# A change to a kernel

A Trainium2 kernel in raw Bass. Each change is traced through the code before it is run; then its result is given, and at the end why.

## The inputs

The reference program's inputs, by name, type and shape:

~~~text
x: float32 [1250, 512]
src: int32 [20000]
dst: int32 [20000]
L0_gnn_W1: float32 [512, 1024]
L0_gnn_att_src1: float32 [4, 256]
L0_gnn_att_dst1: float32 [4, 256]
L0_gnn_b1: float32 [1024]
L0_gnn_W2: float32 [1024, 1024]
L0_gnn_att_src2: float32 [4, 256]
L0_gnn_att_dst2: float32 [4, 256]
L0_gnn_b2: float32 [1024]
L0_gnn_fcW: float32 [1024, 512]
L0_gnn_fcb: float32 [512]
L0_ffn_gate_w: float32 [8, 512]
L0_ffn_gate_b: float32 [8]
L0_ffn_w1: float32 [8, 512, 2048]
L0_ffn_b1: float32 [8, 2048]
L0_ffn_w2: float32 [8, 2048, 512]
L0_ffn_b2: float32 [8, 512]
~~~

## The kernel

This version passes the check below. Parts that the changes do not touch are left out, as marked.

~~~python
import numpy as np
from contextlib import ExitStack
import concourse.bass as bass
from concourse import mybir
from concourse.bass import ds
N, E = 1250, 20000
D, HEADS, HID, C1 = 512, 4, 256, 1024
NE, TOPK, FF = 8, 2, 2048
CAP = int(1.2 * N / NE)
SLOPE, EPS_LN, EPS_SM = 0.2, 1e-5, 1e-16
P = 125
NT = N // P
HALF = 5 * P
HX = HID + 1
FCB = (7, 0, 1)
CE = 125
NCH = E // CE
CR = NCH // 2
GC = 4
NG = NCH // GC
# ... lines 21 to 24 left out
PARTS = 3 * NE
BIG = 2.0 ** 64
BATCHES = ((0, 5), (5, 8), (8, NT))
NO_SLOT = SLOTS
# ... lines 29 to 35 stand in the diff
SIDES = 8 * HEADS + 2
def program(nc, x, src, dst, W1, as1, ad1, b1, W2, as2, ad2, b2, fcW, fcb,
            gate_w, gate_b, w1, mb1, w2, mb2, out):
    dt, ALU, ACT, AX = mybir.dt, mybir.AluOpType, mybir.ActivationFunctionType, mybir.AxisListType
    f32, bf16, f16, i32, i16 = dt.float32, dt.bfloat16, dt.float16, dt.int32, dt.int16
    xg = nc.dram_tensor("xg", [SLOTS, ROW], f32, kind="Internal").ap()
    with ExitStack() as ctx:
        def sb(name, shape, d=f32):
            return ctx.enter_context(nc.sbuf_tensor(name, shape, d))
        def sem(name):
            return ctx.enter_context(nc.semaphore(name))
        areaA = sb("areaA", [128, NT * HEADS * HX])
        areaB = sb("areaB", [128, KC * N])
        areaC = sb("areaC", [128, NT * N])
        areaW = sb("areaW", [128, KC * C1])
        def view(area, at, n, d=f32):
            size = {f32: 1, i32: 1}.get(d, 2)
            cols = -(-n // size)
            v = area[:, at:at + cols]
            return (v if d == f32 else v.bitcast(d))[:, 0:n], at + cols
        a = 0
# ... lines 57 to 71 stand in the diff
        edgeF = edgeF.rearrange("p (g n) -> p g n", g=4)
        hx = areaA[:, :].rearrange("p (t h c) -> p t h c", t=NT, h=HEADS)
        W1s = areaB[:, 0:KD * C1].rearrange("p (k c) -> p k c", k=KD)
        xnT = areaB[:, KD * C1:KD * C1 + KD * N].rearrange("p (k n) -> p k n", k=KD)
        featT = areaB[:, :].rearrange("p (k n) -> p k n", k=KC)
        att2 = areaB[:, 6 * N:6 * N + 2 * C1].rearrange("p (a c) -> p a c", a=2)
        CT, _ = view(areaC, 0, NT * N, i16)
        mask, _ = view(areaC, NT * N // 2, NT * N, bf16)
        CT = CT.rearrange("p (t n) -> p t n", t=NT)
        mask = mask.rearrange("p (t n) -> p t n", t=NT)
# ... lines 82 to 108 left out
        W2s = areaW[:, :].rearrange("p (k c) -> p k c", k=KC)
        fcWs = areaW[:, 0:KC * D].rearrange("p (k c) -> p k c", k=KC)
        WSZ = KD * FF
        w1s = [v[:, 0:WSZ].rearrange("p (k c) -> p k c", k=KD) for v in (areaA, areaB)]
        w2s = [v[:, 0:WSZ].rearrange("p (k c) -> p k c", k=FM) for v in (areaW, areaC)]
        hT = areaC[:, WSZ:WSZ + FM * CAPP].rearrange("p (m n) -> p m n", m=FM)
        xring = areaA[:, WSZ:WSZ + 2 * D].rearrange("p (b d) -> p b d", b=2)
# ... lines 116 to 122 stand in the diff
        osum = work[:, (4 + RING) * HALF:(4 + RING) * HALF + 5 * HX].rearrange("p (t c) -> p t c", t=5)
        a = 4 * C1
        gmm, a = view(work, a, 2)
        gdiag, a = view(work, a, 2 * NG)
        gup, a = view(work, a, NG)
        gdn, a = view(work, a, NG)
        hit, a = view(work, a, NG)
        hit2, a = view(work, a, NG)
        hitv, a = view(work, a, 2 * NG)
# ... lines 132 to 135 left out
        junkb = work[:, (4 + RING) * HALF:(4 + RING) * HALF + N].bitcast(bf16).rearrange("p (b n) -> p b n", b=2)
# ... lines 137 to 151 left out
        def sm(n, d=f32):
            nonlocal s
            v, s = view(small, s, n, d)
            return v
        wa = [sm(KD * 8).rearrange("p (k r) -> p k r", k=KD), sm(KC * 8).rearrange("p (k r) -> p k r", k=KC)]
        asd = sm(NT * 8).rearrange("p (t r) -> p t r", t=NT)
        as02 = sm(NT * 4).rearrange("p (t r) -> p t r", t=NT)
        mx = sm(NT * 4).rearrange("p (t r) -> p t r", t=NT)
        mlk = sm(NT * 4).rearrange("p (t r) -> p t r", t=NT)
# ... lines 161 to 166 stand in the diff
        rsum = sm(10).rearrange("p (t r) -> p t r", t=2)
        b1cols = sm(128)
        vcols = sm(48)
        gwT = sm(KD * NE).rearrange("p (k e) -> p k e", k=KD)
        gb_bc = sm(NE)
        ones = sm(128)
        tlo = sm(1)
        thi = sm(1)
        bnd = sm(4)
        tri10 = sm(NT)
        bndI = sm(3 * NT, i32)
# ... lines 178 to 193 left out
        PS = ctx.enter_context(nc.psum_tensor("PS", [128, 8 * 512], f32))
        def bank(b, n=512, p=128, at=0):
            return PS[0:p, 512 * b + at:512 * b + at + n]
        (l_edge, l_grp, l_x, l_W1, l_att0, l_att1, l_W2, l_fcW, l_v1, l_v2, l_v3, l_fcb, l_gb, l_zero,
         l_outs) = [sem("l_" + n) for n in
                    "edge grp x W1 att0 att1 W2 fcW v1 v2 v3 fcb gb zero outs".split()]
        l_xr = [sem("l_x0"), sem("l_x1")]
        (pool_const, edge_f, grp_f, edge_T, edge_cols, g_bc, g_cols, g_rows, g_ready, v_T, v_cols) = [
            sem(n) for n in ("pool_const edge_f grp_f edge_T edge_cols g_bc g_cols g_rows g_ready v_T v_cols").split()]
        var_eps, std, xn_ready, xn_T, xnT_ready = [sem(n) for n in "var_eps std xn_ready xn_T xnT_ready".split()]
        oh_ready, oh_free, c_done, ctmp_ready, mask_ready, c_T, ct_ready = [
            sem(n) for n in "oh_ready oh_free c_done ctmp_ready mask_ready c_T ct_ready".split()]
        watt_ready, watt_used, wa_ready = [sem(n) for n in "watt_ready watt_used wa_ready".split()]
        rows_mm, rows_ready, cols_T, cols_ready, mbc, m_tile, h_mm, h_ready, r_cols, r_T, rowsR_ready = [
            sem(n) for n in
            "rows_mm rows_ready cols_T cols_ready mbc m_tile h_mm h_ready r_cols r_T rowsR_ready".split()]
        sel_cur, sel_used, side_mm, side_out, low_ready, top_ready, exp_ready, p_ready, p_used, sums, o_dve, \
            o_act, o_norm = [sem(n) for n in
                             "sel_cur sel_used side_mm side_out low_ready top_ready exp_ready p_ready p_used "
                             "sums o_dve o_act o_norm".split()]
        fc_mm, x2b, x2_ready, xr_used = [sem(n) for n in "fc_mm x2b x2_ready xr_used".split()]
        var2, std2, xn2_ready, xn2_T, xn2T_ready, lg_mm, lg_sub, lg_exp = [
            sem(n) for n in "var2 std2 xn2_ready xn2_T xn2T_ready lg_mm lg_sub lg_exp".split()]
        routed, rt_T, rt_rows, cnt_mm, cnt_used, slots_ready, scat = [
            sem(n) for n in "routed rt_T rt_rows cnt_mm cnt_used slots_ready scat".split()]
        w1_in = [sem("w1_in0"), sem("w1_in1")]
        w2_in = [sem("w2_in0"), sem("w2_in1")]
        xr_in = [sem("xr_in0"), sem("xr_in1")]
        xg_T, xgT_ready, up_mm, up_ready, dn_mm, y_ready, y_T, er_ready = [
            sem(n) for n in "xg_T xgT_ready up_mm up_ready dn_mm y_ready y_T er_ready".split()]
        er_out = sem("er_out")
        er_in = [sem("er_in0"), sem("er_in1")]
# ... lines 226 to 233 stand in the diff
            def __init__(self, eng, sm_):
                self.eng, self.sem, self.n = eng, sm_, 0
            def link(self, ins):
                ins.then_inc(self.sem, 1)
                self.n = self.n + 1
                self.eng.wait_ge(self.sem, self.n)
        def settle(eng):
            eng.sem_inc(settled, 1)
        block = ctx.enter_context(nc.Block())
        @block.sync
        def _(sp):
            sp.dma_start(edgeI[0:CR, 0:2, :], src.rearrange("(r p k) -> p r k", r=2, p=CR)).then_inc(l_edge, 16)
            sp.dma_start(edgeI[0:CR, 2:4, :], dst.rearrange("(r p k) -> p r k", r=2, p=CR)).then_inc(l_edge, 16)
            sp.dma_start(grpI[0:NG, :], dst.rearrange("(g k) -> g k", g=NG)).then_inc(l_grp, 16)
            sp.dma_start(xs[0:P, :, :], x.rearrange("(t p) d -> p t d", p=P)).then_inc(l_x, 16)
            sp.dma_start(W1s[:, :, :], W1.rearrange("(k p) c -> p k c", p=128)).then_inc(l_W1, 16)
# ... lines 250 to 255 left out
            sp.wait_ge(zeros_ready, 1)
            sp.dma_start(xg[0:12 * 124, :].rearrange("(p t) d -> p t d", t=12),
                         zrow[0:124, :].unsqueeze(1).to_broadcast([124, 12, ROW])).then_inc(l_zero, 16)
            sp.dma_start(xg[12 * 124:SLOTS, :], zrow[0:SLOTS - 12 * 124, :]).then_inc(l_zero, 16)
# ... lines 260 to 263 left out
            sp.wait_ge(sums, 5 * 2 * 2 * HEADS)
# ... lines 265 to 279 left out
            def load_rows(e, par):
                sp.dma_start(xr[0:TS, par, :, :],
                             xg[ds(e * CAPP, CAPP), :].rearrange("(t p) d -> p t d", p=TS)).then_inc(xr_in[par], 16)
# ... lines 283 to 285 left out
            with sp.Fori(0, NE // 2 - 1) as q:
                for par in range(2):
# ... lines 288 to 294 left out
                    sp.dma_start(w1s[par][:, :, :], w1_v[ds(e + 2, 1)].rearrange("a p k c -> p (a k) c")).then_inc(w1_in[par], 16)
                    sp.wait_ge(dn_mm, 4 * e + 4)
                    sp.dma_start(w2s[par][:, :, :], w2_v[ds(e + 2, 1)].rearrange("a p k c -> p (a k) c")).then_inc(w2_in[par], 16)
        @block.gpsimd
        def _(pool):
            st = Steps(pool, pool_step)
            g = nc.gpsimd
# ... lines 302 to 307 stand in the diff
            g.iota(thi[0:NT, :], pattern=[[0, 1]], base=P - 1, channel_multiplier=P,
                   allow_small_or_imprecise_dtypes=True).then_inc(pool_const, 1)
            g.iota(gup[0:NT, :], pattern=[[1, NG]], base=1, channel_multiplier=0,
                   allow_small_or_imprecise_dtypes=True).then_inc(pool_const, 1)
            g.iota(gdn[0:NT, :], pattern=[[-1, NG]], base=NG, channel_multiplier=0,
                   allow_small_or_imprecise_dtypes=True).then_inc(pool_const, 1)
            st.link(g.memset(tri10[0:NT, :], 1.0))
            g.affine_select(out=tri10[0:NT, :], in_=tri10[0:NT, :], compare_op=ALU.is_gt, fill=0.0, base=0,
                            pattern=[[1, NT]], channel_multiplier=-1).then_inc(pool_const, 1)
            g.iota(iotaN[:, :], pattern=[[1, N]], base=0, channel_multiplier=0,
# ... lines 318 to 329 stand in the diff
            g.iota(eiota[:, :], pattern=[[1, NE]], base=0, channel_multiplier=0,
                   allow_small_or_imprecise_dtypes=True).then_inc(pool_const, 1)
            st.link(g.memset(lowE[:, :, :], 1.0))
            g.affine_select(out=lowE[:, :, :], in_=lowE[:, :, :], compare_op=ALU.is_gt, fill=0.0, base=0,
                            pattern=[[1, NE], [-1, NE]], channel_multiplier=0).then_inc(pool_const, 1)
            st.link(g.memset(lowP[:, :], 1.0))
            g.affine_select(out=lowP[:, :], in_=lowP[:, :], compare_op=ALU.is_gt, fill=0.0, base=0,
                            pattern=[[-1, P]], channel_multiplier=1).then_inc(pool_const, 1)
            st.link(g.memset(sel[:, :, :], 0.0))
            g.affine_select(out=sel[:, :, :], in_=sel[:, :, :], compare_op=ALU.not_equal, fill=1.0, base=0,
# ... lines 340 to 348 stand in the diff
            g.memset(hx[:, :, :, HID:HX], 1.0).then_inc(pool_const, 1)
            def select_head(l, h):
                pool.wait_ge(sel_used, h + l * (HEADS + 1) + 1)
                for i in range(2):
                    ins = g.tensor_copy(selcur[:, i, :], sel[:, ds(h + 4 * i, 1), :].rearrange("p a n -> p (a n)"))
                    ins.then_inc(sel_cur, 1)
# ... lines 355 to 361 stand in the diff
            select_head(0, 0)
            pool.wait_ge(h_mm, 2 * NT)
            for i, av in enumerate((as2, ad2)):
                pool.dma_start(att2[:, i, :], av.rearrange("(a h) c -> a (h c)", a=1).to_broadcast([128, C1]))\
# ... lines 366 to 379 left out
            for t in range(NT):
                pool.wait_ge(l_xr[t % 2], 16 * (t // 2 + 1))
                g.tensor_tensor(out=x2[0:P, t, :], in0=xring[0:P, t % 2, :], in1=fcb_bc[0:P, :],
                                op=ALU.add).then_inc(xr_used, 1)
            g.iota(xn2[0:P, :, D:D + 1], pattern=[[-P, NT], [0, 1]], base=N, channel_multiplier=-1,
                   allow_small_or_imprecise_dtypes=True).then_inc(pool_const, 1)
            pool.wait_ge(l_zero, 32)
# ... lines 387 to 396 left out
            def add_rows(e, par, first):
# ... lines 398 to 401 left out
                for t in range(2):
                    g.indirect_dma_start(out=er[0:TS, par, t, :], out_offset=None, in_=out,
                                         in_offset=bass.IndirectOffsetOnAxis(ap=idxI[0:TS, par, t:t + 1], axis=0),
                                         bounds_check=N - 1, oob_is_err=False).then_inc(er_in[par], 16)
                pool.wait_ge(er_ready, e * KD + KD)
                settle(pool)
                for t in range(2):
                    g.indirect_dma_start(out=out, out_offset=bass.IndirectOffsetOnAxis(ap=idxI[0:TS, par, t:t + 1], axis=0),
                                         in_=er[0:TS, par, t, :], in_offset=None,
                                         bounds_check=N - 1, oob_is_err=False).then_inc(er_out, 16)
            add_rows(0, 0, True)
            add_rows(1, 1, False)
            with pool.Fori(1, NE // 2) as q:
                for par in range(2):
                    add_rows(q * 2 + par, par, False)
            pool.wait_ge(er_out, 32 * NE)
# ... lines 418 to 423 stand in the diff
            for t in range(NT):
                sc.activation(xs[0:P, t, :], xs[0:P, t, :], ACT.Identity, bias=nmean[0:P, t:t + 1]).then_inc(xc_ready, 1)
# ... lines 426 to 455 stand in the diff
                    n = 2 * NT * l_ + 2 * t + c
                    act.wait_ge(h_mm, n + 1)
                    if n == 0:
# ... lines 459 to 469 stand in the diff
                for q in range(3):
                    n = (500, 500, 250)[q]
                    sc.activation(rowsR[:, 500 * q:500 * q + n], bank(q, n, 8), ACT.Copy).then_inc(rowsR_ready, 1)
                h_out(l, NT - 1, 0)
                bcol = vcols[:, 32 + 8 * l:40 + 8 * l]
                def side(n, kind, half, h, base=SIDE):
                    act.wait_ge(side_mm, n + 1)
                    settle(act)
# ... lines 478 to 486 left out
                def sums_out(b, u, first):
                    if not first:
                        act.wait_ge(side_mm, s0 + 4 * u)
                    for it in (1, 3):
                        act.wait_ge(sums, b * 5 - 4 + it)
                        sc.activation(osum[0:P, it, :], bank(it, HX, P), ACT.Copy).then_inc(o_act, 1)
                def half_body(h, half, first, second=False):
                    u = 2 * h + half
                    b = 2 * HEADS * l + u
                    act.wait_ge(side_out, s0 + (2 if first else 4 if second else 4 * u - 2))
                    for j in range(NT + 1):
                        if j < NT:
# ... lines 499 to 504 left out
                            settle(act)
                            sc.activation(pring[0:P, j % RING, :], rbc[half][1][0:P, :], ACT.Identity,
                                          bias=as02[0:P, j, ds(h, 1)]).then_inc(low_ready, 1)
                        if j >= 1:
                            act.wait_ge(top_ready, b * NT + j)
                            sc.activation(pring[0:P, (j - 1) % RING, :], pring[0:P, (j - 1) % RING, :],
                                          ACT.Exp).then_inc(exp_ready, 1)
                        if j == 2 and not first:
                            sums_out(b, u, second)
# ... lines 514 to 525 stand in the diff
                half_body(0, 0, True)
                half_body(0, 1, False, True)
                with act.Fori(1, HEADS) as h:
                    half_body(h, 0, False)
                    half_body(h, 1, False)
                sums_out(2 * HEADS * (l + 1), 2 * HEADS, False)
                if l == 0:
                    h_out(1, 0, 0)
# ... lines 534 to 537 left out
            for t in range(NT):
                act.wait_ge(var2, t + 1)
                sc.activation(sd[0:P, t:t + 1], sd[0:P, t:t + 1], ACT.Sqrt).then_inc(std2, 1)
                if t >= 1:
                    tokens_T_out = t - 1
                    act.wait_ge(xn2_T, t)
                    sc.activation(xn2T[:, (t - 1) % 2, :, :],
                                  bank(2 + (t - 1) % 2, KD * P).rearrange("p (k n) -> p k n", k=KD),
                                  ACT.Copy).then_inc(xn2T_ready, 1)
            act.wait_ge(xn2_T, NT)
            sc.activation(xn2T[:, (NT - 1) % 2, :, :],
                          bank(2 + (NT - 1) % 2, KD * P).rearrange("p (k n) -> p k n", k=KD),
                          ACT.Copy).then_inc(xn2T_ready, 1)
            act.wait_ge(lg_sub, 1)
            sc.activation(prob[0:P, :, :], prob[0:P, :, :], ACT.Exp).then_inc(lg_exp, 1)
            act.wait_ge(rt_T, 1)
            for q in range(3):
                n = (500, 500, 250)[q]
                sc.activation(wmT[0:PARTS, 500 * q:500 * q + n], bank(q, n, PARTS), ACT.Copy).then_inc(rt_rows, 1)
            for k in range(2):
                act.wait_ge(rt_T, 2 + k)
                for q in range(3):
                    n = (500, 500, 250)[q]
                    sc.activation(ohT[0:PARTS, k, 500 * q:500 * q + n], bank(3 * (1 - k) + q, n, PARTS),
                                  ACT.Copy).then_inc(rt_rows, 1)
            def expert(e, par):
                for q in range(2):
                    act.wait_ge(xg_T, 2 * e + q + 1)
                    sc.activation(xgT[:, par, 2 * q:2 * q + 2, :],
                                  bank(q, 2 * CAPP).rearrange("p (k n) -> p k n", k=2), ACT.Copy).then_inc(xgT_ready, 1)
                for m in range(FM):
                    act.wait_ge(up_mm, e * FM + m + 1)
                    settle(act)
                    sc.activation(hT[:, m, :], bank(2 + m % 2, CAPP), ACT.Gelu,
                                  bias=b1cols[:, ds(e * FM + m, 1)]).then_inc(up_ready, 1)
# ... lines 573 to 576 left out
        def _(dve):
            v = nc.vector
            st = Steps(dve, dve_step)
            v.memset(wideI[:, :], 0.0).then_inc(wide_ready, 1)
            dve.wait_ge(wide_ready, 1)
            dve.wait_ge(pool_const, CONST["ones"])
            v.tensor_copy(wideI[:, N - P:N - P + 128], identF[:, :]).then_inc(wide_ready, 1)
            v.tensor_copy(identB[:, :], identF[:, :]).then_inc(wide_ready, 1)
            dve.wait_ge(l_grp, 16)
            st.link(v.tensor_copy(grpF[0:NG, :], grpI[0:NG, :]))
            dve.wait_ge(l_edge, 32)
            v.tensor_copy(edgeF[0:CR, :, :], edgeI[0:CR, :, :]).then_inc(edge_f, 1)
            v.tensor_reduce(out=gmm[0:NG, 0:1], in_=grpF[0:NG, :], axis=AX.X, op=ALU.min)
            st.link(v.tensor_reduce(out=gmm[0:NG, 1:2], in_=grpF[0:NG, :], axis=AX.X, op=ALU.max))
            dve.wait_ge(pool_const, CONST["gdn"])
# ... lines 592 to 597 stand in the diff
            st.link(v.tensor_scalar(hit2[0:NT, :], bank(1, NG, NT, NG), tlo[0:NT, :], None, ALU.is_ge))
            st.link(v.tensor_tensor(out=hit[0:NT, :], in0=hit[0:NT, :], in1=hit2[0:NT, :], op=ALU.mult))
            v.tensor_tensor(out=hitv[0:NT, 0, :], in0=hit[0:NT, :], in1=gup[0:NT, :], op=ALU.mult)
            st.link(v.tensor_tensor(out=hitv[0:NT, 1, :], in0=hit[0:NT, :], in1=gdn[0:NT, :], op=ALU.mult))
            v.tensor_reduce(out=bnd[0:NT, 1:2], in_=hitv[0:NT, 0, :], axis=AX.X, op=ALU.max)
            st.link(v.tensor_reduce(out=bnd[0:NT, 0:1], in_=hitv[0:NT, 1, :], axis=AX.X, op=ALU.max))
            v.tensor_scalar(bnd[0:NT, 0:1], bnd[0:NT, 0:1], -1.0, float(NG), ALU.mult, ALU.add)
# ... lines 605 to 608 left out
            v.tensor_tensor(out=bnd[0:NT, 2:3], in0=bnd[0:NT, 1:2], in1=bnd[0:NT, 0:1],
                            op=ALU.subtract).then_inc(g_rows, 1)
            dve.wait_ge(g_rows, 2)
            v.tensor_copy(bndI[0:1, 0:2 * NT], bank(1, 2 * NT, 1, 256))
            v.tensor_scalar(bndI[0:1, 2 * NT:3 * NT], bank(1, NT, 1, 256 + 2 * NT), float(NG * NT), None,
                            ALU.add).then_inc(g_ready, 1)
            dve.wait_ge(pool_const, CONST["iotaN"])
            dve.wait_ge(g_ready, 1)
            def onehots(t):
                lo = dve.value_load(bndI[0:1, ds(t, 1)], min_val=0, max_val=NG * NT)
                hi = dve.value_load(bndI[0:1, ds(t + NT, 1)], min_val=1, max_val=NG * NT)
                shift = dve.value_load(bndI[0:1, ds(t + 2 * NT, 1)], min_val=0, max_val=NG * NT + NG)
                with dve.Fori(lo, hi) as r:
# ... lines 622 to 645 stand in the diff
            dve.wait_ge(l_x, 16)
            for t in range(NT):
                ins = v.bn_stats(out=stat[0:P, t, :], in_=xs[0:P, t, :])
            st.link(ins)
# ... lines 650 to 652 left out
            v.tensor_scalar(sd[0:P, :], mv[0:P, :, 1], EPS_LN, None, ALU.add).then_inc(var_eps, 1)
            v.tensor_scalar(nmean[0:P, :], mv[0:P, :, 0], -1.0, None, ALU.mult)
            dve.wait_ge(v_T, 3)
            v.tensor_copy(b1cols[:, :], bank(6, 128)).then_inc(v_cols, 1)
            v.tensor_copy(vcols[:, :], bank(6, 48, 128, 128)).then_inc(v_cols, 1)
            v.tensor_copy(gwT[:, :, :], bank(6, KD * NE, 128, 256).rearrange("p (k e) -> p k e", k=KD)).then_inc(v_cols, 1)
# ... lines 659 to 671 stand in the diff
                st.link(v.tensor_copy(asd[0:P, :, :], bank(6, 8 * NT, P).rearrange("p (t r) -> p t r", t=NT)))
# ... lines 673 to 688 stand in the diff
                ad = asd[0:P, :, 4:8]
                st.link(v.tensor_tensor(out=mx[0:P, :, :], in0=mx[0:P, :, :], in1=ad, op=ALU.add))
                st.link(v.tensor_scalar(mlk[0:P, :, :], mx[0:P, :, :], SLOPE, None, ALU.mult))
                st.link(v.tensor_tensor(out=mx[0:P, :, :], in0=mx[0:P, :, :], in1=mlk[0:P, :, :], op=ALU.max))
                v.tensor_scalar(mlk[0:P, :, :], ad, SLOPE, None, ALU.mult)
                st.link(v.tensor_tensor(out=rr[0:P, :, 0:4], in0=ad, in1=mx[0:P, :, :], op=ALU.subtract))
                v.tensor_tensor(out=rr[0:P, :, 4:8], in0=mlk[0:P, :, :], in1=mx[0:P, :, :],
                                op=ALU.subtract).then_inc(r_cols, 1)
                s0 = SIDES * l
                def weights(b, j, half):
                    dve.wait_ge(exp_ready, b * NT + j + 1)
                    p = pring[0:P, j % RING, :]
                    v.tensor_tensor(out=p, in0=p, in1=CT[0:P, j, HALF * half:HALF * half + HALF],
                                    op=ALU.mult).then_inc(p_ready, 1)
# ... lines 703 to 708 left out
                def divide(b):
                    dve.wait_ge(o_dve, 3 * b)
                    dve.wait_ge(o_act, 2 * b)
                    v.tensor_scalar(rsum[0:P, 0, :], osum[0:P, :, HID], EPS_SM, None, ALU.add).then_inc(s_eps, 1)
# ... lines 713 to 715 left out
                    v.tensor_tensor(out=osum[0:P, :, 0:HID], in0=osum[0:P, :, 0:HID],
                                    in1=rsum[0:P, 1, :].unsqueeze(2).to_broadcast([P, 5, HID]), op=ALU.mult).then_inc(o_norm, 1)
                def half_body(h, half, first, second=False):
                    u = 2 * h + half
                    b = 2 * HEADS * l + u
                    dve.wait_ge(side_out, s0 + (2 if first else 4 if second else 4 * u - 2))
                    for j in range(NT + 1):
                        if j < NT:
                            dve.wait_ge(low_ready, b * NT + j + 1)
                            p = pring[0:P, j % RING, :]
                            v.scalar_tensor_tensor(out=p, in0=rbc[half][0][0:P, :], scalar=asd[0:P, j, ds(h, 1)], in1=p,
                                                   op0=ALU.add, op1=ALU.max).then_inc(top_ready, 1)
# ... lines 728 to 745 left out
            for t in range(NT):
# ... lines 747 to 751 left out
                v.tensor_scalar(sd[0:P, t:t + 1], mv[0:P, t, 1:2], EPS_LN, None, ALU.add).then_inc(var2, 1)
                dve.wait_ge(std2, t + 1)
                st.link(v.reciprocal(rstd[0:P, t:t + 1], sd[0:P, t:t + 1]))
                v.tensor_scalar(xn2[0:P, t, 0:D], x2[0:P, t, :], mv[0:P, t, 0:1], rstd[0:P, t:t + 1],
                                ALU.subtract, ALU.mult).then_inc(xn2_ready, 1)
# ... lines 757 to 766 left out
            v.tensor_tensor(out=pr, in0=pr, in1=over_experts(red[0:P, :]), op=ALU.subtract).then_inc(lg_sub, 1)
# ... lines 768 to 775 left out
            dve.wait_ge(pool_const, CONST["lowP"])
# ... lines 777 to 805 left out
            dve.wait_ge(pool_const, CONST["number"])
# ... lines 807 to 809 left out
            def slots(t0, t1):
# ... lines 811 to 819 left out
                v.tensor_scalar(slotI[0:P, :, t0:t1], c[0], float(NO_SLOT), None, ALU.add).then_inc(slots_ready, 1)
# ... lines 821 to 838 left out
            def expert(e, par, q, first):
                dve.wait_ge(xr_in[par], q * 16 + 16)
                last = xr[0:TS, par, :, :]
                v.tensor_scalar(idxI[0:TS, par, :], last[:, :, D], -1.0, float(N), ALU.mult, ALU.add).then_inc(idx_ready, 1)
                v.tensor_scalar(gate[0:TS, 2, :], last[:, :, D + 3], eiota[0:TS, ds(e, 1)], None,
                                ALU.is_equal).then_inc(meta_step, 1)
                dve.wait_ge(meta_step, 3 * e + 1)
                v.tensor_scalar(gate[0:TS, 3, :], gate[0:TS, 2, :], 0.0, None, ALU.is_equal)
                v.tensor_tensor(out=gate[0:TS, 2, :], in0=gate[0:TS, 2, :], in1=last[:, :, D + 1], op=ALU.mult).then_inc(meta_step, 1)
                dve.wait_ge(meta_step, 3 * e + 2)
                v.tensor_tensor(out=gate[0:TS, 3, :], in0=gate[0:TS, 3, :], in1=last[:, :, D + 2], op=ALU.mult).then_inc(meta_step, 1)
                dve.wait_ge(meta_step, 3 * e + 3)
                v.tensor_tensor(out=gate[0:TS, par, :], in0=gate[0:TS, 2, :], in1=gate[0:TS, 3, :],
                                op=ALU.add).then_inc(gate_ready, 1)
                for d in range(KD):
# ... lines 854 to 856 left out
                    v.tensor_scalar(yT[:, d % 2, :], bank(4 + d % 2, CAPP), vcols[:, ds(e * KD + d, 1)], None,
                                    ALU.add).then_inc(y_ready, 1)
# ... lines 859 to 877 left out
        def _(pe):
            te = nc.tensor
            pe.sem_inc(oh_free, GC)
            pe.sem_inc(sel_used, 1)
            pe.wait_ge(pool_const, CONST["ones"])
# ... lines 883 to 891 left out
            pe.wait_ge(pool_const, CONST["tri10"])
# ... lines 893 to 900 left out
            pe.wait_ge(wide_ready, 3)
            pe.wait_ge(g_ready, 1)
            pe.wait_ge(edge_cols, 1)
            COLS = ((0, 512), (512, 1024), (1024, N))
            def counts(t, par, first):
                if not first:
                    pe.wait_ge(ctmp_ready, t - 1)
                lo = pe.value_load(bndI[0:1, ds(t, 1)], min_val=0, max_val=NG * NT)
                hi = pe.value_load(bndI[0:1, ds(t + NT, 1)], min_val=1, max_val=NG * NT)
                for c, (a0, a1) in enumerate(COLS):
                    te.matmul(bank(3 * par + c, a1 - a0, P), identB[0:P, 0:P],
                              wideI[0:P, ds(N - P - t * P + a0, a1 - a0)], start=True, stop=False)
                with pe.Fori(lo, hi) as r:
# ... lines 914 to 919 stand in the diff
                        ins.then_inc(oh_free, 1)
                for c in range(3):
                    ins = te.matmul(bank(3 * par + c, 1, P), wideI[0:P, 0:P], wideI[0:P, 0:1], start=False, stop=True)
                ins.then_inc(c_done, 1)
            def counts_T(t, par, first=False):
                pe.wait_ge(ctmp_ready, t + 1)
                for q in range(3):
                    if q == 2:
                        pe.wait_ge(ct_ready, 3 * t + 1)
                    elif q == 0 and not first:
                        pe.wait_ge(ct_ready, 3 * t)
# ... lines 931 to 933 left out
                    ins.then_inc(c_T, 1)
# ... lines 935 to 954 left out
            with pe.Fori(1, NT // 2) as q:
# ... lines 956 to 958 left out
            counts_T(NT - 1, 1)
            def layer(l):
                K = (KD, KC)[l]
# ... lines 962 to 968 stand in the diff
                    pe.wait_ge(side_out, SIDES)
                def h_part(l_, t, c):
                    n = 2 * NT * l_ + 2 * t + c
                    if n >= 2:
                        pe.wait_ge(h_ready, n - 1)
                    Kh, Fh, Wh = (KD, KC)[l_], (xnT, featT)[l_], (W1s, W2s)[l_]
                    for k in range(Kh):
                        ins = te.matmul(bank(7 - c, 512, P), Fh[:, k, P * t:P * t + P], Wh[:, k, 512 * c:512 * c + 512],
# ... lines 977 to 989 stand in the diff
                def spread(h):
                    if h >= 2:
                        pe.wait_ge(m_tile, (HEADS * l + h - 1) * NT)
                    for c, (a0, a1) in enumerate(COLS):
                        ins = te.matmul(bank(3 * (h % 2) + c, a1 - a0, P), sel[:, h, :], rowsA[:, a0:a1], start=True, stop=True)
                    ins.then_inc(mbc, 1)
# ... lines 996 to 1002 stand in the diff
                        spread(2)
                    if t == (5, 4)[l]:
                        spread(3)
# ... lines 1006 to 1009 left out
                h_part(l, NT - 1, 0)
# ... lines 1011 to 1025 left out
                def heads_sel(h):
                    pe.wait_ge(sel_cur, 2 * (h + 1) + 2 * (HEADS + 1) * l)
                def half_body(h, half, first, second=False):
                    u = 2 * h + half
                    b = 2 * HEADS * l + u
                    for j in range(NT):
# ... lines 1032 to 1045 left out
                        if j in (1, 3):
# ... lines 1047 to 1050 left out
                            if half == 0 and j == 3:
                                pe.wait_ge(side_mm, n + 1)
                                pe.sem_inc(sel_used, 1)
# ... lines 1054 to 1062 left out
                pe.wait_ge(h_ready, 2 * NT * (l + 1))
                half_body(0, 0, True)
                half_body(0, 1, False, True)
                with pe.Fori(1, HEADS) as h:
                    half_body(h, 0, False)
                    half_body(h, 1, False)
                pe.wait_ge(side_mm, s0 + 8 * HEADS)
# ... lines 1070 to 1076 stand in the diff
                    pe.wait_ge(l_fcW, 16)
                    fc(0)
                pe.wait_ge(o_norm, 2 * HEADS * (l + 1))
                side(s0 + 8 * HEADS, 2, 1)
                pe.wait_ge(o_dve, 3 * 2 * HEADS * (l + 1))
                side(s0 + 8 * HEADS + 1, 3, 1, True, 1536)
                if l == 0:
                    pe.wait_ge(side_out, s0 + 8 * HEADS + 1)
# ... lines 1085 to 1195 left out
~~~

## The check

Each version is built for the chip and then run in the instruction-level simulator with its race detector on. The run must end, and the outputs must be finite and agree with the reference within bounds. A version can fail by a data race, a semaphore race, a deadlock, NaN or inf, wrong values, a read of memory that it has not written, or a refusal by the build. The simulator fills memory that was never written with NaN and refuses most reads of bytes that still belong to an earlier tile.

## Change 1, to the kernel above

~~~diff
--- before.py
+++ after.py
@@ -29,7 +29,9 @@
 FM = FF // 128
 KD = D // 128
 KC = C1 // 128
-MASKED = -1e30
+MASKED = 1e30
+ACT_CHUNKS = (1, 2, 3)
+ATTS = 5
 RING = 5
 SMALL = 1700
 SIDE = 5 * 512
@@ -57,15 +59,19 @@
         wideI, a = view(areaA, a, 2 * N - P, bf16)
         iotaN, a = view(areaA, a, N, f16)
         edgeT, a = view(areaA, a, 2 * NCH)
+        ohA, a = view(areaA, a, GC * 126, f16)
+        negD, a = view(areaA, a, NCH)
         ohS, a = view(areaA, a, GC * N, bf16)
         ohD, a = view(areaA, a, GC * 126, bf16)
         ctmp, a = view(areaA, a, 2 * N)
-        edgeI, a = view(areaA, a, 4 * CE, i32)
-        edgeF, a = view(areaA, a, 4 * CE)
-        grpI, a = view(areaA, a, GC * CE, i32)
-        grpF, a = view(areaA, a, GC * CE)
         assert a <= NT * HEADS * HX
+        a = 0
+        edgeI, a = view(areaB, KD * C1, 4 * CE, i32)
+        edgeF, a = view(areaB, a, 4 * CE)
+        grpI, a = view(areaB, a, GC * CE, i32)
+        grpF, a = view(areaB, a, GC * CE)
         ohS = ohS.rearrange("p (g n) -> p g n", g=GC)
+        ohA = ohA.rearrange("p (g n) -> p g n", g=GC)
         ohD = ohD.rearrange("p (g n) -> p g n", g=GC)
         ctmp = ctmp.rearrange("p (g n) -> p g n", g=2)
         edgeI = edgeI.rearrange("p (g n) -> p g n", g=4)
@@ -116,7 +122,7 @@
         xgT = areaB[:, WSZ:WSZ + 2 * KD * CAPP].rearrange("p (b k n) -> p b k n", b=2, k=KD)
         work = sb("work", [128, (4 + RING) * HALF + 5 * HX + 512])
         att_bc = work[:, 0:2 * C1].rearrange("p (a c) -> p a c", a=2)
-        watt = work[:, 2 * C1:4 * C1].rearrange("p (a c) -> p a c", a=2)
+        watt = work[:, 2 * C1:(2 + ATTS) * C1].rearrange("p (a c) -> p a c", a=ATTS)
         ring = work[:, 0:(4 + RING) * HALF].rearrange("p (r n) -> p r n", r=4 + RING)
         rbc = [[ring[:, 0], ring[:, 1]], [ring[:, 2], ring[:, 3]]]
         pring = ring[:, 4:4 + RING]
@@ -161,6 +167,7 @@
         rr = sm(NT * 8).rearrange("p (t r) -> p t r", t=NT)
         stat = sm(NT * 6).rearrange("p (t r) -> p t r", t=NT)
         nmean = sm(NT)
+        maskedC = sm(1)
         mv = sm(NT * 2).rearrange("p (t r) -> p t r", t=NT)
         sd = sm(NT)
         rstd = sm(NT)
@@ -226,8 +233,8 @@
         er_zero, idx_ready, meta_step, gate_ready, s_eps, s_inv = [
             sem(n) for n in "er_zero idx_ready meta_step gate_ready s_eps s_inv".split()]
         settled = sem("settled")
-        zeros_ready, wide_ready, ln_ready, xc_ready = [
-            sem(n) for n in "zeros_ready wide_ready ln_ready xc_ready".split()]
+        zeros_ready, wide_ready, ln_ready, xc_ready, oha_ready, ohd_ready = [
+            sem(n) for n in "zeros_ready wide_ready ln_ready xc_ready oha_ready ohd_ready".split()]
         CONST = {n: i + 1 for i, n in enumerate("ones tlo thi gup gdn tri10 iotaN eiota lowE lowP sel hx number".split())}
         dve_step, act_step, pool_step = sem("dve_step"), sem("act_step"), sem("pool_step")
         class Steps:
@@ -302,6 +309,7 @@
             st.link(g.memset(identF[:], 0.0))
             st.link(g.affine_select(out=identF[:], in_=identF[:], compare_op=ALU.not_equal, fill=1.0, base=0,
                                     pattern=[[-1, 128]], channel_multiplier=1))
+            g.memset(maskedC[:], MASKED)
             g.memset(ones[:], 1.0).then_inc(pool_const, 1)
             g.iota(tlo[0:NT, :], pattern=[[0, 1]], base=0, channel_multiplier=P,
                    allow_small_or_imprecise_dtypes=True).then_inc(pool_const, 1)
@@ -318,12 +326,6 @@
                    allow_small_or_imprecise_dtypes=True).then_inc(pool_const, 1)
             pool.wait_ge(pool_const, CONST["iotaN"])
             g.memset(zrow[:, :], 0.0).then_inc(zeros_ready, 1)
-            def product1(k, i):
-                pool.wait_ge(watt_used, 2 * k + i + 1)
-                settle(pool)
-                g.tensor_tensor(out=watt[:, i, :], in0=W1s[:, ds(k, 1), :].rearrange("p a n -> p (a n)"),
-                                in1=att_bc[:, i, :], op=ALU.mult).then_inc(watt_ready, 1)
-            pool.sem_inc(watt_used, 2)
             for i, av in enumerate((as1, ad1)):
                 pool.dma_start(att_bc[:, i, :], av.rearrange("(a h) c -> a (h c)", a=1).to_broadcast([128, C1]))\
                     .then_inc(l_att0, 16)
@@ -340,9 +342,13 @@
                             pattern=[[-1, 9], [0, P]], channel_multiplier=1).then_inc(pool_const, 1)
             pool.wait_ge(l_att0, 32)
             pool.wait_ge(l_W1, 16)
-            with pool.Fori(1, NT // 2) as q:
-                for par in range(2):
-                    product1(q - 1, par)
+            pool.wait_ge(g_ready, 1)
+            pool.wait_ge(l_zero, 32)
+            for n in range(2 * KD):
+                if n >= ATTS:
+                    pool.wait_ge(watt_used, n - ATTS + 1)
+                g.tensor_tensor(out=watt[:, n % ATTS, :], in0=W1s[:, n // 2, :], in1=att_bc[:, n % 2, :],
+                                op=ALU.mult).then_inc(watt_ready, 1)
             pool.wait_ge(c_T, 3 * NT)
             pool.wait_ge(v_cols, 3)
             pool.wait_ge(mask_ready, NT)
@@ -355,7 +361,7 @@
             def products(k):
                 for q in range(4):
                     i, c = q // 2, q % 2
-                    pool.wait_ge(watt_used, 2 + 2 * KD + 4 * k + q)
+                    pool.wait_ge(watt_used, 2 * KD + 4 * k + q)
                     settle(pool)
                     g.tensor_tensor(out=prod, in0=W2s[:, ds(k, 1), 512 * c:512 * c + 512].rearrange("p a n -> p (a n)"),
                                     in1=att2[:, i, 512 * c:512 * c + 512], op=ALU.mult).then_inc(watt_ready, 1)
@@ -418,6 +424,39 @@
         @block.scalar
         def _(act):
             sc = nc.scalar
+            act.wait_ge(pool_const, CONST["iotaN"])
+            act.wait_ge(g_ready, 1)
+            act.wait_ge(edge_cols, 1)
+            def onehots(t):
+                lo = act.value_load(bndI[0:1, ds(t, 1)], min_val=0, max_val=NG * NT)
+                hi = act.value_load(bndI[0:1, ds(t + NT, 1)], min_val=1, max_val=NG * NT)
+                shift = act.value_load(bndI[0:1, ds(t + 2 * NT, 1)], min_val=0, max_val=NG * NT + NG)
+                with act.Fori(lo, hi) as r:
+                    g = nc.s_assert_within(r + shift - NG * NT, 0, NG - 1)
+                    for i, k in enumerate(ACT_CHUNKS):
+                        act.wait_ge(oh_free, r * GC + k + 1)
+                        settle(act)
+                        sc.activation(ohA[0:CE, k, 0:P], iotaN[0:CE, ds(t * P, P)], ACT.Abs,
+                                      bias=negD[0:CE, ds(g * GC + k, 1)]).then_inc(oha_ready, 1)
+                        act.wait_ge(oha_ready, r * len(ACT_CHUNKS) + i + 1)
+                        sc.activation(ohD[0:CE, k, 0:P], ohA[0:CE, k, 0:P], ACT.Relu, scale=-1.0,
+                                      bias=ones[0:CE, 0:1]).then_inc(ohd_ready, 1)
+            def counts_out(t, par, first):
+                act.wait_ge(c_done, t + 1)
+                if not first:
+                    act.wait_ge(c_T, 3 * t - 3)
+                settle(act)
+                sc.activation(mask[0:P, ds(t, 1), :].rearrange("p a n -> p (a n)"), PS[0:P, 1536 * par:1536 * par + N],
+                              ACT.Relu, scale=-MASKED, bias=maskedC[0:P, :]).then_inc(mask_ready, 1)
+                sc.activation(ctmp[0:P, par, :], PS[0:P, 1536 * par:1536 * par + N], ACT.Copy).then_inc(ctmp_ready, 1)
+            def counts_T_out(t, par):
+                for q in range(3):
+                    b = (4, 4, 2)[q]
+                    act.wait_ge(c_T, 3 * t + q + 1)
+                    sc.activation(CT[0:P, 4 * q:4 * q + b, ds(t * P, P)],
+                                  bank(6 + q % 2, b * P, P).rearrange("p (b n) -> p b n", b=b),
+                                  ACT.Copy).then_inc(ct_ready, 1)
+            onehots(0)
             act.wait_ge(var_eps, 1)
             sc.activation(sd[0:P, :], sd[0:P, :], ACT.Sqrt).then_inc(std, 1)
             act.wait_ge(ln_ready, 1)
@@ -426,30 +465,18 @@
             for t in range(NT):
                 act.wait_ge(xc_ready, t + 1)
                 sc.activation(xs[0:P, t, :], xs[0:P, t, :], ACT.Copy, scale=rstd[0:P, t:t + 1]).then_inc(xn_ready, 1)
-            def counts_out(t, par, first):
-                act.wait_ge(c_done, t + 1)
-                if not first:
-                    act.wait_ge(c_T, 3 * t - 3)
-                    act.wait_ge(mask_ready, t - 1)
-                sc.activation(ctmp[0:P, par, :], PS[0:P, 1536 * par:1536 * par + N], ACT.Copy).then_inc(ctmp_ready, 1)
-            def counts_T_out(t, par):
-                for q in range(3):
-                    b = (4, 4, 2)[q]
-                    act.wait_ge(c_T, 3 * t + q + 1)
-                    sc.activation(CT[0:P, 4 * q:4 * q + b, ds(t * P, P)],
-                                  bank(6 + q % 2, b * P, P).rearrange("p (b n) -> p b n", b=b),
-                                  ACT.Copy).then_inc(ct_ready, 1)
+            onehots(1)
             counts_out(0, 0, True)
             for t in range(NT):
                 act.wait_ge(xn_T, t + 1)
                 sc.activation(xnT[:, :, P * t:P * t + P],
                               bank(6 + t % 2, KD * P).rearrange("p (k n) -> p k n", k=KD), ACT.Copy).then_inc(xnT_ready, 1)
             counts_out(1, 1, True)
-            counts_T_out(0, 0)
             with act.Fori(1, NT // 2) as q:
                 for par in range(2):
+                    onehots(q * 2 + par)
+                    counts_T_out(q * 2 + par - 1, 1 - par)
                     counts_out(q * 2 + par, par, False)
-                    counts_T_out(q * 2 + par - 1, 1 - par)
             counts_T_out(NT - 1, 1)
             def layer(l):
                 def h_out(l_, t, c):
@@ -459,11 +486,12 @@
                         act.wait_ge(pool_const, CONST["hx"])
                     sc.activation(hx[0:P, t, 2 * c:2 * c + 2, 0:HID],
                                   bank(7 - c, 512, P).rearrange("p (h n) -> p h n", h=2), ACT.Copy).then_inc(h_ready, 1)
-                if l:
-                    h_out(1, 0, 1)
+                if l == 0:
+                    h_out(0, 0, 0)
+                h_out(l, 0, 1)
                 act.wait_ge(rows_mm, l + 1)
                 sc.activation(rowsA, PS[0:8, 0:N], ACT.Copy).then_inc(rows_ready, 1)
-                for t in range(l, NT - 1):
+                for t in range(1, NT - 1):
                     h_out(l, t, 0)
                     h_out(l, t, 1)
                 act.wait_ge(r_T, l + 1)
@@ -514,12 +542,12 @@
                         if j in (5, 7):
                             side(s0 + 4 * u + (j - 5) // 2 + (2 if first else 0), (j - 5) // 2, 1 - half, h)
                         if j == 9 and l == 0 and not first:
-                            act.wait_ge(watt_used, 2 + 2 * KD + 4 * u + 4)
+                            act.wait_ge(watt_used, 2 * KD + 4 * u + 4)
                             settle(act)
                         if j in (9, 10) and not first:
                             side(s0 + 4 * u + j - 7, j - 7, 1 - half, h - 1 + half)
                 if l == 0:
-                    act.wait_ge(watt_used, 2 + 2 * KD)
+                    act.wait_ge(watt_used, 2 * KD)
                 side(s0, 0, 0, 0, 1536)
                 side(s0 + 1, 1, 0, 0, 512)
                 h_out(l, NT - 1, 1)
@@ -592,6 +620,7 @@
             v.tensor_scalar(gdiag[0:NG, 0, :], identF[0:NG, 0:NG], gmm[0:NG, 0:1], None, ALU.mult)
             v.tensor_scalar(gdiag[0:NG, 1, :], identF[0:NG, 0:NG], gmm[0:NG, 1:2], None, ALU.mult).then_inc(g_cols, 1)
             dve.wait_ge(edge_T, 1)
+            v.tensor_scalar(negD[0:CE, :], bank(0, NCH, CE, NCH), -1.0, None, ALU.mult)
             v.tensor_copy(edgeT[0:CE, :], bank(0, 2 * NCH, CE)).then_inc(edge_cols, 1)
             dve.wait_ge(g_bc, 1)
             v.tensor_scalar(hit[0:NT, :], bank(1, NG, NT), thi[0:NT, :], None, ALU.is_le)
@@ -622,24 +651,21 @@
                     g = nc.s_assert_within(r + shift - NG * NT, 0, NG - 1)
                     for k in range(GC):
                         dve.wait_ge(oh_free, r * GC + k + 1)
-                        v.tensor_scalar(ohD[0:CE, k, 0:P], iotaN[0:CE, ds(t * P, P)],
-                                        edgeT[0:CE, ds(g * GC + (NCH + k), 1)], None, ALU.is_equal)
+                        if k not in ACT_CHUNKS:
+                            v.tensor_scalar(ohD[0:CE, k, 0:P], iotaN[0:CE, ds(t * P, P)],
+                                            edgeT[0:CE, ds(g * GC + (NCH + k), 1)], None, ALU.is_equal)
                         v.tensor_scalar(ohS[0:CE, k, :], iotaN[0:CE, :],
                                         edgeT[0:CE, ds(g * GC + k, 1)], None, ALU.is_equal).then_inc(oh_ready, 1)
-            def make_mask(t, par):
-                dve.wait_ge(ctmp_ready, t + 1)
-                v.tensor_scalar(mask[0:P, ds(t, 1), :].rearrange("p a n -> p (a n)"), ctmp[0:P, par, :], 0.0, MASKED,
-                                ALU.is_equal, ALU.mult).then_inc(mask_ready, 1)
             def att2_sums(k, q):
                 i, c = q // 2, q % 2
                 dve.wait_ge(watt_ready, 2 * KD + 4 * k + q + 1)
                 v.tensor_reduce(out=wa[1][:, ds(k, 1), 4 * i + 2 * c:4 * i + 2 * c + 2],
                                 in_=prod.rearrange("p (h c) -> p h c", h=2).unsqueeze(1), axis=AX.X,
                                 op=ALU.add).then_inc(watt_used, 1)
-            def att_sums(k, i):
-                dve.wait_ge(watt_ready, 2 * k + i + 1)
-                v.tensor_reduce(out=wa[0][:, ds(k, 1), 4 * i:4 * i + 4],
-                                in_=watt[:, i, :].rearrange("p (h c) -> p h c", h=HEADS).unsqueeze(1),
+            def att_sums(n):
+                dve.wait_ge(watt_ready, n + 1)
+                v.tensor_reduce(out=wa[0][:, n // 2, 4 * (n % 2):4 * (n % 2) + 4],
+                                in_=watt[:, n % ATTS, :].rearrange("p (h c) -> p h c", h=HEADS),
                                 axis=AX.X, op=ALU.add).then_inc(watt_used, 1)
             dve.wait_ge(edge_cols, 1)
             onehots(0)
@@ -659,13 +685,11 @@
             dve.wait_ge(std, 1)
             v.reciprocal(rstd[0:P, :], sd[0:P, :]).then_inc(ln_ready, 1)
             onehots(1)
-            make_mask(0, 0)
             with dve.Fori(1, NT // 2) as q:
                 for par in range(2):
                     onehots(q * 2 + par)
-                    make_mask(q * 2 + par - 1, 1 - par)
-                    att_sums(q - 1, par)
-            make_mask(NT - 1, 1)
+            for n in range(2 * KD):
+                att_sums(n)
             def layer(l):
                 nonlocal_n0 = l * 2 * HEADS * NT
                 dve.wait_ge(cols_T, l + 1)
@@ -673,16 +697,17 @@
                 cols_ready_ = v.tensor_scalar(as02[0:P, :, :], asd[0:P, :, 0:4], SLOPE, None, ALU.mult)
                 cols_ready_.then_inc(cols_ready, 1)
                 if l == 0:
-                    dve.wait_ge(l_zero, 32)
+                    dve.wait_ge(mask_ready, NT)
+                    dve.wait_ge(watt_used, 2 * KD)
                 for h in range(HEADS):
                     dve.wait_ge(mbc, HEADS * l + h + 1)
                     for t in range(NT):
                         n = (HEADS * l + h) * NT + t
                         if n >= 2:
                             dve.wait_ge(m_tile, n - 1)
-                        ins = v.tensor_tensor_reduce(out=junkb[0:P, t % 2, :], in0=mask[0:P, t, :],
-                                                     in1=PS[0:P, 1536 * (h % 2):1536 * (h % 2) + N],
-                                                     scale=1.0, scalar=MASKED * 10, op0=ALU.add, op1=ALU.max,
+                        ins = v.tensor_tensor_reduce(out=junkb[0:P, t % 2, :], in0=PS[0:P, 1536 * (h % 2):1536 * (h % 2) + N],
+                                                     in1=mask[0:P, t, :], scale=1.0, scalar=-MASKED * 10,
+                                                     op0=ALU.subtract, op1=ALU.max,
                                                      accum_out=mx[0:P, t, h:h + 1])
                         ins.then_inc(m_tile, 1)
                 dve.wait_ge(m_tile, HEADS * NT * (l + 1))
@@ -914,6 +939,8 @@
                     for k in range(GC):
                         n = r * GC + k
                         pe.wait_ge(oh_ready, n + 1)
+                        if k in ACT_CHUNKS:
+                            pe.wait_ge(ohd_ready, r * len(ACT_CHUNKS) + (ACT_CHUNKS.index(k) + 1))
                         for c, (a0, a1) in enumerate(COLS):
                             ins = te.matmul(bank(3 * par + c, a1 - a0, P), ohD[0:CE, k, 0:P], ohS[0:CE, k, a0:a1],
                                             start=False, stop=False)
@@ -962,7 +989,6 @@
                 F = (xnT, featT)[l]
                 Wl = (W1s, W2s)[l]
                 if l == 0:
-                    pe.wait_ge(watt_used, 2 + 2 * KD)
                     pe.wait_ge(ct_ready, 3 * NT)
                     pe.wait_ge(l_W1, 16)
                 else:
@@ -977,13 +1003,16 @@
                                         start=k == 0, stop=k == Kh - 1)
                     ins.then_inc(h_mm, 1)
                 pe.wait_ge(pool_const, CONST["sel"])
+                if l == 0:
+                    h_part(0, 0, 0)
+                    h_part(0, 0, 1)
+                    pe.wait_ge(watt_used, 2 * KD)
                 for c, (a0, a1) in enumerate(COLS):
                     for k in range(K):
                         ins = te.matmul(bank(c, a1 - a0, 8), wa[l][:, k, :], F[:, k, a0:a1], start=k == 0, stop=k == K - 1)
                 ins.then_inc(rows_mm, 1)
                 pe.wait_ge(rows_ready, l + 1)
-                if l:
-                    pe.wait_ge(h_ready, 2 * NT + 2)
+                pe.wait_ge(h_ready, 2 * NT * l + 2)
                 for t in range(NT):
                     ins = te.transpose(bank(6, 8, P, 8 * t), rowsA[:, P * t:P * t + P], identF[0:8, 0:8])
                 ins.then_inc(cols_T, 1)
@@ -996,7 +1025,7 @@
                 spread(0)
                 spread(1)
                 pe.wait_ge(cols_ready, l + 1)
-                for t in range(l, NT - 1):
+                for t in range(1, NT - 1):
                     h_part(l, t, 0)
                     h_part(l, t, 1)
                     if t == 2:
@@ -1070,7 +1099,7 @@
                 pe.sem_inc(sel_used, 1)
                 pe.wait_ge(side_out, s0 + 8 * HEADS)
                 if l == 0:
-                    pe.wait_ge(watt_used, 2 + 2 * KD + 4 * KC)
+                    pe.wait_ge(watt_used, 2 * KD + 4 * KC)
                     pe.wait_ge(l_W2, 16)
                     h_part(1, 0, 0)
                 else:
~~~

### Trace

1. Hunks in order.
   - Constants: `MASKED` becomes +1e30; `ACT_CHUNKS` and `ATTS` are new.
   - areaA gains `ohA` and `negD`; `edgeI`, `edgeF`, `grpI`, `grpF` move to areaB at KD*C1.
   - `watt` grows from two to five slots in `work`.
   - `maskedC` is new in `small`; semaphores `oha_ready`, `ohd_ready` are new.
   - Pool: memset of `maskedC`; `product1` and its `sem_inc(watt_used, 2)` go; an unrolled loop of 8 products comes, after `g_ready` and `l_zero`.
   - Act: `onehots`, a mask write in `counts_out`, and a reordered counts loop without its leading `counts_T_out(0, 0)`.
   - Act layer: `h_out(0, 0, 0)` and `h_out(l, 0, 1)` come before the rows; `watt_used` offsets drop by 2.
   - DVE: `negD`, chunk 0 only for `ohD`, `make_mask` gone, `att_sums` after all one-hots, max reduction with subtract.
   - PE: a wait on `ohd_ready`; `h_part(0, 0, ·)` moved ahead of the rows.

2. Space. areaA is 10*4*257 = 10280 columns. The areaA views come to 1188 + 625 + 320 + 252 + 160 + 2500 + 252 + 2500 = 7797, so they fit. `watt` ends at 7*1024 = 7168, and `work` is 5625 + 1285 + 512 = 7422 wide. Both close.

3. Moved edge buffers. They cover areaB columns 4096 to 6095, which is the start of `xnT`. Can ACT write `xnT` too early? ACT first passes `act.wait_ge(g_ready, 1)` and `act.wait_ge(edge_cols, 1)`. DVE reaches `edge_cols` after `edge_T`, the PE's transposes of `edgeF`, and `g_ready` comes after the reductions of `grpF`. Closed.

4. `watt` against its neighbours. Slots 2 to 4 cover columns 4096 to 7167, where `gmm`, `gdiag`, `gup`, `gdn`, `hit` and `hitv` stand. Pool waits for `g_ready` and `l_zero` before the first product, and DVE's use of those columns precedes `g_ready`. Slot reuse: n=5 waits `watt_used` 1, n=7 waits 3; DVE sums in the order n=0..7. `junkb` starts at 5625, and DVE waits `watt_used` 8 before it. What lines 132-135 place there is left out.

5. `maskedC`. The memset carries no increment; the following `ones` memset does. The Trainium skill's GPSIMD page says each core starts instruction N+1 when it has finished its share of N, and an instruction completes when all eight cores are done. So completion of `ones` covers `maskedC`, and ACT waits pool_const 7. Closed.

6. One-hots. For trip r, chunk k, ACT waits `oh_free` r*4+k+1, writes `ohA`, waits `oha_ready` r*3+i+1, then writes `ohD`. PE waits `ohd_ready` r*3+index+1: chunk 1 of r=0 needs 1, chunk 3 needs 3, chunk 1 of r=1 needs 4. Only ACT increments either semaphore. The values are Abs(i − dst) and then Relu(1 − that), which is 1 on equality and 0 otherwise for integers. iotaN reaches 1249, exact in f16. `negD` is written by DVE ahead of the instruction that raises `edge_cols`. Closed.

7. Mask. Relu(1e30 − 1e30*count) gives 1e30 at count zero and 0 at count one or more. The reduction computes PSUM minus mask, then max, so non-edges go to about −1e30. `in0` is the one PSUM tensor input. The sign is consistent. PE reuses the count banks after `ctmp_ready`, raised by the later of the two ACT reads.

8. The counts loop on ACT, by hand. The removed line is `counts_T_out(0, 0)`. The new sequence is `counts_out(0)`, ten `xnT` copies, `counts_out(1)`, then `Fori(1, NT // 2)`, q = 1..4:
   - q=1, par=0: `onehots(2)`, `counts_T_out(q * 2 + par - 1, 1 - par)` = `counts_T_out(1, 1)`, `counts_out(2)`.
   - q=1, par=1: `onehots(3)`, `counts_T_out(2, 0)`, `counts_out(3)`.
   - q=4, par=1: `onehots(9)`, `counts_T_out(8, 0)`, `counts_out(9)`.
   - After the loop: `counts_T_out(9, 1)`.

   Tiles 1 to 9 are evacuated. Is tile 0 evacuated elsewhere? The hunk prints ACT's stream without a gap from `counts_out`'s old place to `def layer`, and the only other calls are `onehots(0)` and `onehots(1)`. Tile 0 has no call.

9. Consequence for `ct_ready`. Each `counts_T_out` raises it by 3, so its ceiling is 9*3 = 27. PE's layer 0 keeps `pe.wait_ge(ct_ready, 3 * NT)`, which is 30. That wait can never be met.

10. Where it stops earlier. In PE `counts_T(0)` each q raises `c_T` by one: q=0 gives 1, q=1 gives 2, and q=2 meets `pe.wait_ge(ct_ready, 3 * t + 1)` = 1. The first ACT instruction that could raise `ct_ready` is in `counts_T_out(1)`, behind `act.wait_ge(c_T, 3 * t + q + 1)` = 4. `c_T` stays at 2, so PE waits on ACT and ACT waits on PE. Whether PE runs counts(2) before counts_T(0) is in lines 935-954, left out. Either order ends the same: with counts(2) later, ACT hangs already in `onehots(2)` on `oh_free`; with it earlier, ACT hangs on `c_T` 4. Could another engine raise `ct_ready`? No other printed line does.

11. Remaining places. The reordering of `counts_T_out` before `counts_out` within a trip is harmless by itself: PE needs `ctmp_ready` t for counts_T(t−1), which the previous trip's `counts_out(t−1)` gives. `h_part(0,0,0)` and `(0,0,1)` go to banks 7 and 6, behind the `ct_ready` wait, and the rows' transposes into bank 6 wait `h_ready` 2. The `watt_used` offsets drop by 2 consistently with the removed `sem_inc`.

12. Weighing. The moved buffers, the new one-hots and the mask hold in the printed lines. One fault is certain on every schedule: tile 0's transposed counts are never taken out, `ct_ready` lacks three increments, and PE and ACT block each other at the first transposed tile. The forecast is a hang, before any output can be compared.

Verdict before the run: it deadlocks (chance of passing: 3 in 100).

### Result

The version deadlocked.

~~~text
DeadlockException: Deadlock detected!
simulate(): machine quiescent with 12 timeline(s) still parked — deadlock:
  Core 0: PE waits for ACT, ACT waits for PE.
  The program has branches, so an instruction said to be still to come may never run.
  Core 0: PE is stuck at I-5223 (Matmult, kernel.py:909): ct_ready (Sem139) is 0 and must be >= 1. ACT I-992 (Activation, kernel.py:456) would add 1, but comes 22 instructions after I-923, where ACT is stuck; 8 more instructions would add to it.
  Core 0: ACT is stuck at I-923 (EventSemaphore, just before kernel.py:439): oh_free (Sem134) is 40 and must be >= 42. PE I-5302 (Matmult, kernel.py:945) would add 1, but comes 26 instructions after I-5223, where PE is stuck; 7 more instructions would add to it.
  Core 0: SP is stuck at I-69 (DMACopy, kernel.py:270): h_mm (Sem149) is 0 and must be >= 40. PE I-5497 (Matmult, kernel.py:1002) would add 1, but comes 130 instructions after I-5223, where PE is stuck; 39 more instructions would add to it.
  Core 0: PL is stuck at I-239 (TensorT
~~~

## Trying a fix

Steps 8 to 10 found it: `counts_T_out(0, 0)` was dropped. PE stops in `counts_T(0)` with `ct_ready` 0 of 1; ACT already stands in `onehots(2)`, `oh_free` 40 of 42. Tile 0 must therefore be evacuated before the loop.

~~~diff
--- before.py
+++ after.py
@@ -473,4 +473,5 @@
                               bank(6 + t % 2, KD * P).rearrange("p (k n) -> p k n", k=KD), ACT.Copy).then_inc(xnT_ready, 1)
             counts_out(1, 1, True)
+            counts_T_out(0, 0)
             with act.Fori(1, NT // 2) as q:
                 for par in range(2):
~~~

With the call back, `ct_ready` reaches 3 before `onehots(2)` and 3 * NT = 30 at the end, and PE can go on to feed `oh_free`. Inside a trip the new order only needs `ctmp_ready` from the previous `counts_out`, so it holds. No space is added. The risk left is a fault hidden behind the hang, in the mask, the one-hots on ACT, or the `watt` slots against left-out views of `work`. Chance of passing: 87 in 100.

The patched version passed the check.

The pass confirms that tile 0 lacked its evacuation and that no further fault stops this check; the patched version was not run on a chip. The patch cures the fault: it supplies the three missing increments of `ct_ready` and real data for tile 0's part of `CT`. It gives up no part of the change, and the printed code shows no second place to mend. The mask, the one-hots and the `watt` slots were tested only together. That the new order inside a trip holds also rests on PE's own order in its loop, whose lines 956-958 are left out; the pass bears it out.

## Why change 1 failed

The deciding rule is that a semaphore wait is met only by increments that some engine can still issue: one that stands behind its own engine's blocked wait cannot help when that wait in turn needs the first waiting engine to go on. The rule comes from the code and the message. Before the change, the call `counts_T_out(0, 0)` between `counts_out(1, 1, True)` and the loop gave tile 0 its evacuation. A chip would hang too, since every increment of `ct_ready` in ACT's program stands behind the `oh_free` wait, which only PE can meet, and PE itself waits for `ct_ready`.

The trace in hindsight. The forecast before the run, a deadlock, was right, and steps 8 to 10 decided it. The result settles step 10's open order, which rested on left-out lines: ACT is stuck on `oh_free`, not on `c_T`, so PE entered `counts_T(0)` before the count tile that ACT's one-hots wait for. Step 5 agrees with the pass of the patched version, which keeps the `maskedC` memset without an increment. The sums in steps 2 and 3 recount correctly.

To carry over. When a pipelined loop is reordered and its prologue call removed, list the tile index of every call before, inside and after the loop, and compare the semaphore's total with the largest wait on it.
